# A change to a kernel

A Trainium2 kernel in raw Bass. Each change is traced through the code before it is run; then its result is given, and at the end why.

## The inputs

From the reference program:

~~~python
kernel_name = 'mk_conv_preact_d2_conv_nchw256_r4_9e6244'
_drawn_inputs = setup_inputs
def setup_inputs(seed: int=0):
    np.random.seed(seed)
    _w = jnp.asarray
    def _rec_inputs():
        import jax
        import jax.numpy as jnp
        _gk = jax.random.key(seed)
        x = -0.000125 + 0.9999 * jax.random.normal(jax.random.fold_in(_gk, 1), (2, 64, 64, 64), jnp.float32)
        return x
    x = _rec_inputs()
    def _L0_conv_setup():
        import jax, jax.numpy as jnp
        import numpy as np
        B, N, D = (2, 64, 64)
        key = jax.random.key(seed)
        ks = jax.random.split(key, 9)
        s = 1.0 / np.sqrt(D)
        return {'pair_repr': jax.random.normal(ks[0], (B, N, N, D), dtype=jnp.float32), 'Wa': jax.random.uniform(ks[1], (D, D), jnp.float32, -s, s), 'ba': jax.random.uniform(ks[2], (D,), jnp.float32, -s, s), 'Wb': jax.random.uniform(ks[3], (D, D), jnp.float32, -s, s), 'bb': jax.random.uniform(ks[4], (D,), jnp.float32, -s, s), 'Wg': jax.random.uniform(ks[5], (D, D), jnp.float32, -s, s), 'bg': jax.random.uniform(ks[6], (D,), jnp.float32, -s, s), 'Wo': jax.random.uniform(ks[7], (D, D), jnp.float32, -s, s), 'bo': jax.random.uniform(ks[8], (D,), jnp.float32, -s, s)}
    _L0_conv_all = _L0_conv_setup()
    _L0_conv_in = {k: v for k, v in _L0_conv_all.items() if k in ('Wa', 'ba', 'Wb', 'bb', 'Wg', 'bg', 'Wo', 'bo')}
    del _L0_conv_all
    def _L1_conv_setup():
        import jax, jax.numpy as jnp
        import numpy as np
        from jax import lax
        B, C, H, W = (8, 64, 32, 32)
        KS = 4
        key = jax.random.key(seed)
        x = jax.random.normal(key, (B, C, H, W), dtype=jnp.float32)
        k1 = jnp.array([1.0, 3.0, 3.0, 1.0], dtype=jnp.float32)
        k2 = jnp.outer(k1, k1)
        k2 = k2 / k2.sum() * 4.0
        filt = jnp.broadcast_to(k2[None, None, :, :], (C, 1, KS, KS)).astype(jnp.float32)
        return {'x': x, 'filt': filt}
    _L1_conv_all = _L1_conv_setup()
    _L1_conv_in = {k: v for k, v in _L1_conv_all.items() if k in ('filt',)}
    del _L1_conv_all
    return {'x': x, 'L0_conv_Wa': _L0_conv_in['Wa'], 'L0_conv_ba': _L0_conv_in['ba'], 'L0_conv_Wb': _L0_conv_in['Wb'], 'L0_conv_bb': _L0_conv_in['bb'], 'L0_conv_Wg': _L0_conv_in['Wg'], 'L0_conv_bg': _L0_conv_in['bg'], 'L0_conv_Wo': _L0_conv_in['Wo'], 'L0_conv_bo': _L0_conv_in['bo'], 'L1_conv_filt': _L1_conv_in['filt']}
def setup_inputs(seed=0):
    import zlib
    import numpy as np
    out = dict(_drawn_inputs(seed))
    spreads = {}
    factors = {}
    for name, (base, spread) in spreads.items():
        noise = np.random.default_rng([zlib.crc32(name.encode()), seed]).standard_normal(out[name].shape)
        drawn = base * np.exp(spread * noise) if base else spread * noise
        out[name] = jnp.asarray(drawn.astype(out[name].dtype))
    for name, factor in factors.items():
        out[name] = (out[name] * factor).astype(out[name].dtype)
    return out
~~~

## The kernel

This version passes the check below.

~~~python
import numpy as np
import concourse.bass as bass
from concourse import mybir
from contextlib import ExitStack
WAVES = 4
ROWS = 8
CH = 4
TAPS = 16
def place():
    p = np.arange(128)
    return p // 8, p % 8
def mask_columns():
    p = np.arange(128)
    c, q = place()
    average = (c[:, None] // 2 == c[None, :] // 2) / 16.0
    above = (p[:, None] == p[None, :] + 1) & (q[None, :] != 7)
    bottom = average * (q == 7)[None, :]
    return [m.astype(np.float32) for m in (average, np.eye(128), above, bottom)]
def parameter_columns(Wa, ba, Wb, bb, Wg, bg, Wo, bo, filt):
    order = (8 * np.arange(8)[None, :] + np.arange(8)[:, None]).reshape(64)
    wa = np.concatenate([Wa[:, order]] * 2, axis=0)
    wg, wb, wo = (np.concatenate([m] * 2, axis=0) for m in (Wg, Wb, Wo))
    cols = np.tile(np.stack([ba[order], bg], axis=1), (2, 1))
    rows = np.tile(np.concatenate([bb, bo])[None, :], (128, 1))
    channel = 16 * np.arange(WAVES)[None, :] + place()[0][:, None]
    taps = filt.reshape(64, TAPS)[channel].reshape(128, WAVES * TAPS)
    return [wa, wg, wb, wo, cols, rows, taps]
def preact_pair_mix_blur(nc, x, params, out):
    fp32 = mybir.dt.float32
    ALU = mybir.AluOpType
    ACT = mybir.ActivationFunctionType
    B, C, H, D = x.shape
    UNITS = 2 * WAVES
    LAST = WAVES - 1
    EPS = 1e-5
    def slab_view(image, w, b):
        return image[b, 16 * w:16 * w + 16, :, :].rearrange("c (q r) d -> (c q) (r d)", r=ROWS)
    ctx = ExitStack()
    with ctx:
        def sb(name, shape):
            return ctx.enter_context(nc.sbuf_tensor(name, shape, fp32))
        def pb(name, shape):
            return ctx.enter_context(nc.psum_tensor(name, shape, fp32))
        def sem(name):
            return ctx.enter_context(nc.semaphore(name))
        par = sb("par", [128, params.shape[1]])
        ends = np.cumsum([0, 128, 128, 128, 128, 64, 64, 64, 64, 2, 2 * D, WAVES * TAPS]).tolist()
        average, ident, above, bottom, W_A, W_G, W_B, W_O, bcol, brow, ftap = (
            par[:, a:b] for a, b in zip(ends, ends[1:]))
        MASKS = ends[2]
        bb = brow[:, 0:D].rearrange("p (b n d) -> p b n d", b=1, n=1)
        bo = brow[:, D:2 * D].rearrange("p (n d) -> p n d", n=1)
        ftap = ftap.rearrange("p (w a b) -> p w a b", w=WAVES, a=4)
        xs = sb("xs", [128, WAVES, 2, ROWS, D])
        gn = sb("gn", [128, WAVES, ROWS, 2, D])
        xb = sb("xb", [128, WAVES, 2, ROWS, D])
        rt = sb("rt", [128, WAVES, ROWS * 128])
        at = sb("at", [128, 2, 2, CH, D])
        bsb = sb("bsb", [128, 2, 2, CH, D])
        gate = sb("gate", [128, 2, 2, 256])
        zt = sb("zt", [128, WAVES, ROWS * 128])
        x1 = sb("x1", [128, WAVES, 2, ROWS + 1, D + 1])
        x1b = sb("x1b", [128, ROWS, D])
        y = sb("y", [128, WAVES, 2, ROWS, D])
        prod = sb("prod", [128, 2, 2, ROWS, D])
        part = sb("part", [128, 2, WAVES, 2, 6])
        mv = sb("mv", [128, 2, WAVES, 2, 2])
        minus = sb("minus", [128, 2, 2, WAVES, 2])
        nmu = minus[:, :, 0, :, :]
        dev = sb("dev", [128, 2, WAVES, 2])
        square = sb("square", [128, 2, WAVES, 2])
        veps = sb("veps", [128, 2, WAVES, 2])
        rstd = sb("rstd", [128, 2, WAVES, 2])
        coef = sb("coef", [128, WAVES, 2, 5])
        terms = sb("terms", [128, WAVES, 2, 5])
        beta = coef[:, :, :, 4]
        taps = terms[:, :, 0, 0:4]
        tsum = sb("tsum", [128, WAVES])
        diag = sb("diag", [128, 4, 128])
        half = sb("half", [128, 4])
        warm = sb("warm", [128, 1])
        zeros = sb("zeros", [128, 128])
        ps_ag = pb("ps_ag", [128, 2, 512])
        ps_ab = pb("ps_ab", [128, 2, 512])
        ps_ot = pb("ps_ot", [128, 2, 512])
        ps_f = pb("ps_f", [128, 512])
        ps_s = pb("ps_s", [128, 512])
        last_acc = ps_ab[:, 1, :].rearrange("p (r d) -> p r d", d=D)
        MEANS, SQUARES, COPY = 0, 16, 24
        def below(w):
            return (ps_ot[:, 0, 0:2 * D] if w == LAST else ps_f[:, 0:2 * D]).rearrange("p (b d) -> p b d", b=2)
        masks_in, params_in = sem("masks_in"), sem("params_in")
        xs_in = [[sem(f"xs_in{w}_{b}") for b in range(2)] for w in range(WAVES)]
        stored = sem("stored")
        half_set, zeros_set = sem("half_set"), sem("zeros_set")
        dve_step, pool_step = sem("dve_step"), sem("pool_step")
        to_stat, stat_done, veps_ready = sem("to_stat"), sem("stat_done"), sem("veps_ready")
        minus_ready = sem("minus_ready")
        rstd_done, gn0_ready, gn_ready, xb_ready = sem("rstd_done"), sem("gn0_ready"), sem("gn_ready"), sem("xb_ready")
        t_done, rt_ready, rt0_dve = sem("t_done"), sem("rt_ready"), sem("rt0_dve")
        a_done, at_ready = sem("a_done"), sem("at_ready")
        b_done, bsb_ready = sem("b_done"), sem("bsb_ready")
        g_done, gate_ready = sem("g_done"), sem("gate_ready")
        ab_done, zt_ready = sem("ab_done"), sem("zt_ready")
        o_done, x1_ready = sem("o_done"), sem("x1_ready")
        taps_ready, diag_ready, nt_ready = sem("taps_ready"), sem("diag_ready"), sem("nt_ready")
        pad_ready, halo_done, halo_ready = sem("pad_ready"), sem("halo_done"), sem("halo_ready")
        coef_ready, prod_ready = sem("coef_ready"), sem("prod_ready")
        base0_ready, base1_ready = sem("base0_ready"), sem("base1_ready")
        right_ready = sem("right_ready")
        add_done, y_dve = sem("add_done"), sem("y_dve")
        last_base, last_sum, last_shift = sem("last_base"), sem("last_sum"), sem("last_shift")
        block = ctx.enter_context(nc.Block())
        XJOBS = [range(0, 1), range(1, 2), range(2, 4)]
        X1JOB = len(XJOBS)
        def nth(job, step):
            return 2 * job + step + 1
        def job_of(tile, job):
            k, ws = (0, XJOBS[job]) if job < X1JOB else (1, range(job - X1JOB, job - X1JOB + 1))
            cols = tile[:, k, ws.start:ws.stop]
            return cols.rearrange("p w b -> p (w b)") if len(cols.shape) == 3 else cols.rearrange("p w b s -> p (w b) s")
        def both_of(job):
            k, ws = (0, XJOBS[job]) if job < X1JOB else (1, range(job - X1JOB, job - X1JOB + 1))
            return minus[:, k, :, ws.start:ws.stop, :].rearrange("p s w b -> p s (w b)")
        def columns(job):
            return 2 * len(XJOBS[job]) if job < X1JOB else 2
        def unit_of(wave, n):
            return wave.rearrange("p (r t n x) -> p n t r x", r=ROWS, t=2, n=2)[:, n]
        def by_row(half):
            return half.rearrange("p t (r x) -> p t r x", r=ROWS)
        def rows_of(wave, n):
            return wave.rearrange("p (i r q) -> p i r q", r=ROWS, q=8)[:, :, 4 * n:4 * n + 4, :]
        def by_image(bank):
            return bank.rearrange("p (r i q) -> p i r q", r=4, q=8)
        @block.sync
        def _(sp):
            def load(w, b):
                sp.dma_start(xs[:, w, b, :, :].rearrange("p r d -> p (r d)"),
                             slab_view(x, w, b)).then_inc(xs_in[w][b], 16)
            load(0, 0)
            load(0, 1)
            sp.dma_start(par[:, 0:MASKS], params[:, 0:MASKS]).then_inc(masks_in, 16)
            sp.dma_start(par[:, MASKS:], params[:, MASKS:]).then_inc(params_in, 16)
            for w in range(1, WAVES):
                for b in range(2):
                    load(w, b)
            def store(w, b):
                sp.dma_start(slab_view(out, w, b),
                             y[:, w, b, :, :].rearrange("p r d -> p (r d)")).then_inc(stored, 16)
            for w in range(LAST):
                for b in range(2):
                    sp.wait_ge(add_done, 2 * w + b + 1)
                    store(w, b)
            for b in range(2):
                sp.wait_ge(y_dve, b + 1)
                store(LAST, b)
            sp.wait_ge(stored, 16 * 2 * WAVES)
        @block.gpsimd
        def _(pool):
            own_steps = [0]
            def link(ins):
                own_steps[0] += 1
                ins.then_inc(pool_step, 1)
                pool.wait_ge(pool_step, own_steps[0])
            def inverse_root(job):
                pool.wait_ge(veps_ready, job + 1)
                nc.gpsimd.tensor_tensor(job_of(rstd, job), job_of(veps, job), half[:, 0:columns(job)],
                                        ALU.pow).then_inc(rstd_done, 1)
            def filter_coefs(w):
                inverse_root(X1JOB + w)
                pool.wait_ge(rstd_done, X1JOB + w + 1)
                pool.wait_ge(nt_ready, w + 1)
                last = nc.gpsimd.tensor_tensor(
                    coef[:, w, :, :], terms[:, w, :, :],
                    rstd[:, 1, w, :].rearrange("p (b o) -> p b o", o=1).broadcast_to([128, 2, 5]), ALU.mult)
                if w < LAST:
                    link(last)
                    last = nc.gpsimd.tensor_scalar(coef[:, w, :, 0], coef[:, w, :, 0], 1.0, 1.0, ALU.add, ALU.mult)
                last.then_inc(coef_ready, 1)
            def filter_base(w):
                pool.wait_ge(coef_ready, w + 1)
                nc.gpsimd.tensor_scalar(y[:, w, 0, :, :], x1[:, w, 0, 0:ROWS, 0:D], coef[:, w, 0, 0:1], beta[:, w, 0:1],
                                        ALU.mult, ALU.add).then_inc(base0_ready, 1)
            def normalise(w):
                for b in range(2):
                    last = nc.gpsimd.tensor_scalar(gn[:, w, :, b, :], xs[:, w, b, :, :], nmu[:, 0, w, b:b + 1],
                                                   rstd[:, 0, w, b:b + 1], ALU.add, ALU.mult)
                last.then_inc(gn_ready, 1)
            def add_bo(w):
                for b in range(2):
                    pool.wait_ge(xs_in[w][b], 16)
                    nc.gpsimd.tensor_tensor(xb[:, w, b, :, :], xs[:, w, b, :, :],
                                            bo.broadcast_to([128, ROWS, D]), ALU.add).then_inc(xb_ready, 1)
            def add_product(w, b, k):
                n = 2 * w + b
                pool.wait_ge(prod_ready, 2 * n + k + 1)
                return nc.gpsimd.tensor_tensor(y[:, w, b, :, :], y[:, w, b, :, :], prod[:, n % 2, k, :, :], ALU.add)
            def add_products(w, b):
                pool.wait_ge(right_ready, 2 * w + b + 1)
                link(add_product(w, b, 0))
                add_product(w, b, 1).then_inc(add_done, 1)
            nc.gpsimd.memset(half[:], -0.5).then_inc(half_set, 1)
            pool.wait_ge(half_set, 1)
            inverse_root(0)
            pool.wait_ge(params_in, 16)
            pool.wait_ge(gn0_ready, 2)
            add_bo(0)
            inverse_root(1)
            pool.wait_ge(rstd_done, 2)
            normalise(1)
            add_bo(1)
            pool.wait_ge(taps_ready, 1)
            for k in range(4):
                last = nc.gpsimd.tensor_scalar(diag[:, k, :], ident, taps[:, LAST, k:k + 1], 0.0, ALU.mult, ALU.add)
            last.then_inc(diag_ready, 1)
            add_bo(2)
            inverse_root(2)
            pool.wait_ge(rstd_done, 3)
            normalise(2)
            normalise(3)
            add_bo(3)
            filter_coefs(0)
            filter_base(0)
            add_products(0, 0)
            add_products(0, 1)
            filter_coefs(1)
            filter_base(1)
            add_products(1, 0)
            add_products(1, 1)
            filter_coefs(2)
            filter_base(2)
            filter_coefs(LAST)
            add_products(2, 0)
            pool.wait_ge(right_ready, 6)
            add_product(2, 1, 0).then_inc(add_done, 1)
        @block.scalar
        def _(act):
            act.wait_ge(half_set, 1)
            nc.scalar.activation(warm[:], half[:, 0:1], ACT.Sigmoid)
            def transposed_out(w, n):
                act.wait_ge(t_done, 2 * w + n + 1)
                nc.scalar.activation(rows_of(rt[:, w, :], n), by_image(ps_ot[:, n, :]), ACT.Copy).then_inc(rt_ready, 1)
            def a_out(g):
                act.wait_ge(a_done, g + 1)
                if g >= 2:
                    act.wait_ge(ab_done, g - 1)
                nc.scalar.activation(at[:, g % 2, :, :, :].rearrange("p b c j -> p b (c j)"), ps_ag[:, :, 0:256],
                                     ACT.Identity, bias=bcol[:, 0:1]).then_inc(at_ready, 1)
            def gate_out(g):
                act.wait_ge(g_done, g + 1)
                if g >= 2:
                    act.wait_ge(zt_ready, g - 1)
                nc.scalar.activation(gate[:, g % 2, :, :], ps_ag[:, :, 256:512], ACT.Sigmoid, bias=bcol[:, 1:2]).then_inc(gate_ready, 1)
            def halo_out(w):
                act.wait_ge(halo_done, w + 1)
                nc.scalar.activation(x1[:, w, :, ROWS, 0:D], below(w), ACT.Copy).then_inc(halo_ready, 1)
                act.wait_ge(minus_ready, X1JOB + w + 1)
                nc.scalar.activation(x1[:, w, :, :, D],
                                     nmu[:, 1, w, :].rearrange("p (b r) -> p b r", r=1).broadcast_to([128, 2, ROWS + 1]),
                                     ACT.Copy, scale=-1.0).then_inc(pad_ready, 1)
                nc.scalar.activation(terms[:, w, :, 4], nmu[:, 1, w, :], ACT.Copy,
                                     scale=tsum[:, w:w + 1]).then_inc(nt_ready, 1)
            def filter_base1(w):
                act.wait_ge(coef_ready, w + 1)
                if w >= 1:
                    act.wait_ge(right_ready, 2 * w)
                nc.scalar.activation(ps_f[:].rearrange("p (r d) -> p r d", d=D), x1[:, w, 1, 0:ROWS, 0:D], ACT.Identity,
                                     bias=beta[:, w, 1:2], scale=coef[:, w, 1, 0:1]).then_inc(base1_ready, 1)
            def filter_product(w, b, k):
                n = 2 * w + b
                act.wait_ge(coef_ready, w + 1)
                act.wait_ge(halo_ready, w + 1)
                if n >= 2:
                    act.wait_ge(add_done, n - 1)
                nc.scalar.activation(prod[:, n % 2, k, :, :], x1[:, w, b, 1:ROWS + 1, k:D + k], ACT.Copy,
                                     scale=coef[:, w, b, k + 2:k + 3]).then_inc(prod_ready, 1)
            transposed_out(0, 0)
            act.wait_ge(params_in, 16)
            for g in range(UNITS):
                w, n = divmod(g, 2)
                a_out(g)
                if n == 0:
                    if w >= 2:
                        halo_out(w - 2)
                    gate_out(g)
                    if w >= 2:
                        filter_product(w - 2, 0, 0)
                else:
                    if w >= 2:
                        filter_product(w - 2, 0, 1)
                    if w + 1 < WAVES:
                        transposed_out(w + 1, 0)
                        transposed_out(w + 1, 1)
                    gate_out(g)
                    if w >= 2:
                        filter_base1(w - 2)
                        filter_product(w - 2, 1, 0)
                        filter_product(w - 2, 1, 1)
            halo_out(LAST - 1)
            act.wait_ge(x1_ready, 2 * LAST + 1)
            nc.scalar.activation(last_acc, x1[:, LAST, 0, 0:ROWS, 0:D], ACT.Copy,
                                 scale=taps[:, LAST, 0:1]).then_inc(last_base, 1)
            filter_product(LAST - 1, 0, 0)
            filter_product(LAST - 1, 0, 1)
            halo_out(LAST)
            filter_base1(LAST - 1)
            act.wait_ge(nt_ready, WAVES)
            act.wait_ge(add_done, 2 * LAST - 2)
            nc.scalar.activation(prod[:, 1, 1, :, :], x1[:, LAST, 0, 1:ROWS + 1, 0:D], ACT.Identity,
                                 bias=terms[:, LAST, 0, 4:5], scale=taps[:, LAST, 2:3]).then_inc(last_shift, 1)
            filter_product(LAST - 1, 1, 0)
            act.wait_ge(coef_ready, WAVES)
            nc.scalar.activation(x1b[:], x1[:, LAST, 1, 0:ROWS, 0:D], ACT.Identity,
                                 bias=beta[:, LAST, 1:2]).then_inc(last_base, 1)
        @block.vector
        def _(dve):
            steps = [0]
            def link(ins):
                steps[0] += 1
                ins.then_inc(dve_step, 1)
                dve.wait_ge(dve_step, steps[0])
            def x_part(w, b):
                dve.wait_ge(xs_in[w][b], 16)
                return nc.vector.bn_stats(part[:, 0, w, b, :], xs[:, w, b, :, :].rearrange("p r d -> p (r d)"))
            def x1_part(w, b):
                dve.wait_ge(x1_ready, 2 * w + b + 1)
                ins = nc.vector.bn_stats(part[:, 1, w, b, :], x1[:, w, b, 0:ROWS, 0:D])
                if b == 1:
                    link(ins)
            def aggregate(job):
                for n in range(columns(job)):
                    last = nc.vector.bn_aggr(job_of(mv, job)[:, n, :], job_of(part, job)[:, n, :])
                last.then_inc(to_stat, 1)
            def deviation(job):
                n = columns(job)
                mean = ps_s[:, MEANS:MEANS + n]
                dve.wait_ge(stat_done, nth(job, 0))
                nc.vector.tensor_scalar(both_of(job), ps_s[:, MEANS:MEANS + 16].rearrange("p (s n) -> p s n", s=2)[:, :, 0:n],
                                        -1.0, None, ALU.mult).then_inc(minus_ready, 1)
                nc.vector.tensor_tensor(job_of(dev, job), job_of(mv, job)[:, :, 0], mean, ALU.subtract)
                link(nc.vector.tensor_tensor(ps_s[:, COPY:COPY + n], job_of(mv, job)[:, :, 0], mean, ALU.subtract))
                nc.vector.tensor_tensor(job_of(square, job), job_of(dev, job), ps_s[:, COPY:COPY + n],
                                        ALU.mult).then_inc(to_stat, 1)
            def variance(job):
                n = columns(job)
                dve.wait_ge(stat_done, nth(job, 1))
                nc.vector.scalar_tensor_tensor(job_of(veps, job), ps_s[:, SQUARES:SQUARES + n], EPS, both_of(job)[:, 1, :],
                                               ALU.add, ALU.subtract).then_inc(veps_ready, 1)
            def b_out(g):
                dve.wait_ge(b_done, g + 1)
                if g >= 2:
                    dve.wait_ge(ab_done, g - 1)
                nc.vector.tensor_tensor(
                    bsb[:, g % 2, :, :, :],
                    ps_ab[:, :, 256:512].rearrange("p b (c l) -> p b c l", l=D),
                    bb.broadcast_to([128, 2, CH, D]), ALU.add).then_inc(bsb_ready, 1)
            def z_out(g):
                w, n = divmod(g, 2)
                dve.wait_ge(gate_ready, g + 1)
                dve.wait_ge(ab_done, g + 1)
                nc.vector.tensor_tensor(unit_of(zt[:, w, :], n), by_row(ps_ab[:, :, 0:256]), by_row(gate[:, g % 2, :, :]),
                                        ALU.mult).then_inc(zt_ready, 1)
            def x1_out(w, b):
                if b == 0:
                    dve.wait_ge(o_done, w + 1)
                dve.wait_ge(xb_ready, 2 * w + b + 1)
                nc.vector.tensor_tensor(x1[:, w, b, 0:ROWS, 0:D], ps_ot[:, b, :].rearrange("p (r d) -> p r d", d=D),
                                        xb[:, w, b, :, :], ALU.add).then_inc(x1_ready, 1)
            def filter_right(w, b):
                dve.wait_ge((base0_ready, base1_ready)[b], w + 1)
                dve.wait_ge(pad_ready, w + 1)
                base = (y[:, w, 0, :, :], ps_f[:].rearrange("p (r d) -> p r d", d=D))[b]
                nc.vector.scalar_tensor_tensor(y[:, w, b, :, :], x1[:, w, b, 0:ROWS, 1:D + 1], coef[:, w, b, 1:2], base,
                                               ALU.mult, ALU.add).then_inc(right_ready, 1)
            def filter_right_both(w):
                dve.wait_ge(base1_ready, w + 1)
                dve.wait_ge(halo_ready, w + 1)
                acc = ps_f[:].rearrange("p (r d) -> p r d", d=D)
                link(nc.vector.scalar_tensor_tensor(acc, x1[:, w, 1, 0:ROWS, 1:D + 1], coef[:, w, 1, 1:2], acc,
                                                    ALU.mult, ALU.add))
                nc.vector.scalar_tensor_tensor(y[:, w, 1, :, :], x1[:, w, 1, 1:ROWS + 1, 1:D + 1], coef[:, w, 1, 3:4], acc,
                                               ALU.mult, ALU.add).then_inc(right_ready, 1)
            def last_tap(k):
                row, col = k // 2, k % 2
                link(nc.vector.scalar_tensor_tensor(last_acc, x1[:, LAST, 0, row:ROWS + row, col:D + col],
                                                    taps[:, LAST, k:k + 1], last_acc, ALU.mult, ALU.add))
            nc.vector.memset(zeros[:], 0.0).then_inc(zeros_set, 1)
            for b in range(2):
                last = x_part(0, b)
            link(last)
            aggregate(0)
            deviation(0)
            variance(0)
            dve.wait_ge(rstd_done, 1)
            dve.wait_ge(minus_ready, 1)
            for n in range(2):
                for b in range(2):
                    last = nc.vector.tensor_scalar(gn[:, 0, 4 * n:4 * n + 4, b, :], xs[:, 0, b, 4 * n:4 * n + 4, :],
                                                   nmu[:, 0, 0, b:b + 1], rstd[:, 0, 0, b:b + 1], ALU.add, ALU.mult)
                last.then_inc(gn0_ready, 1)
            x_part(1, 0)
            dve.wait_ge(t_done, 2)
            nc.vector.tensor_copy(rows_of(rt[:, 0, :], 1), by_image(ps_ot[:, 1, :])).then_inc(rt0_dve, 1)
            link(x_part(1, 1))
            aggregate(1)
            x_part(2, 0)
            deviation(1)
            dve.wait_ge(params_in, 16)
            for b in range(2):
                nc.vector.tensor_copy(terms[:, :, b, 0:4].rearrange("p w (a b) -> p w a b", b=2), ftap[:, :, 1:4:2, 1:4:2])
            nc.vector.tensor_reduce(tsum[:], ftap[:, :, 1:4:2, 1:4:2], mybir.AxisListType.XY, ALU.add).then_inc(taps_ready, 1)
            dve.wait_ge(taps_ready, 1)
            for g in range(UNITS):
                w, n = divmod(g, 2)
                if g == 0:
                    variance(1)
                    b_out(0)
                    x_part(2, 1)
                    x_part(3, 0)
                    z_out(0)
                elif g == 1:
                    link(x_part(3, 1))
                    b_out(1)
                    aggregate(2)
                    z_out(1)
                elif n == 0:
                    job = 2 if g == 2 else X1JOB + w - 2
                    deviation(job)
                    variance(job)
                    b_out(g)
                    x1_out(w - 1, 0)
                    x1_out(w - 1, 1)
                    z_out(g)
                    if w >= 2:
                        filter_right(w - 2, 0)
                else:
                    b_out(g)
                    x1_part(w - 1, 0)
                    if w == LAST:
                        z_out(g)
                    x1_part(w - 1, 1)
                    aggregate(X1JOB + w - 1)
                    if w < LAST:
                        z_out(g)
                    if w >= 2:
                        filter_right(w - 2, 1)
            job = X1JOB + LAST
            x1_out(LAST, 0)
            deviation(job - 1)
            x1_out(LAST, 1)
            variance(job - 1)
            x1_part(LAST, 0)
            x1_part(LAST, 1)
            aggregate(job)
            deviation(job)
            filter_right(LAST - 1, 0)
            variance(job)
            dve.wait_ge(last_base, 1)
            dve.wait_ge(pad_ready, WAVES)
            last_tap(1)
            dve.wait_ge(halo_ready, WAVES)
            last_tap(3)
            filter_right_both(LAST - 1)
            dve.wait_ge(last_shift, 1)
            link(nc.vector.tensor_tensor(last_acc, last_acc, prod[:, 1, 1, :, :], ALU.add))
            dve.wait_ge(rstd_done, job + 1)
            nc.vector.scalar_tensor_tensor(y[:, LAST, 0, :, :], last_acc, rstd[:, 1, LAST, 0:1], x1[:, LAST, 0, 0:ROWS, 0:D],
                                           ALU.mult, ALU.add).then_inc(y_dve, 1)
            dve.wait_ge(last_base, 2)
            dve.wait_ge(last_sum, 1)
            nc.vector.scalar_tensor_tensor(y[:, LAST, 1, :, :], ps_ag[:, 0, :].rearrange("p (r d) -> p r d", d=D),
                                           rstd[:, 1, LAST, 1:2], x1b[:], ALU.mult, ALU.add).then_inc(y_dve, 1)
        @block.tensor
        def _(pe):
            def idle_products(n, bank=ps_ab[:, 0, :]):
                for _ in range(n):
                    nc.tensor.matmul(bank[:, 0:128], zeros[:], zeros[:], start=True, stop=True)
            def stat_product(job, step):
                n = columns(job)
                pe.wait_ge(to_stat, nth(job, step))
                if step == 0:
                    if job >= 1:
                        pe.wait_ge(veps_ready, job)
                    nc.tensor.matmul(ps_s[:, MEANS:MEANS + 16].rearrange("p (s n) -> p s n", s=2)[:, :, 0:n], average,
                                     job_of(mv, job).rearrange("p n s -> p s n"), start=True,
                                     stop=True).then_inc(stat_done, 1)
                else:
                    pe.wait_ge(minus_ready, job + 1)
                    nc.tensor.matmul(ps_s[:, SQUARES:SQUARES + n], average, job_of(square, job), start=True,
                                     stop=True).then_inc(stat_done, 1)
            def transposes(w, n):
                if w == 0:
                    pe.wait_ge(gn0_ready, n + 1)
                else:
                    pe.wait_ge(gn_ready, w)
                    if w >= 2:
                        pe.wait_ge(x1_ready, 2 * w - 2)
                for r in range(4):
                    last = nc.tensor.matmul(
                        ps_ot[:, n, 128 * r:128 * r + 128].rearrange("p (x t q) -> p t x q", t=2, q=8),
                        gn[:, w, 4 * n + r, :, :].rearrange("p b d -> p (b d)"),
                        ident.rearrange("p (t x q) -> p t x q", t=2, q=8), start=True, stop=True, is_transpose=True)
                last.then_inc(t_done, 1)
            def unit_images(g, b, t):
                w, n = divmod(g, 2)
                return rt[64 * b:64 * b + 64, w, 512 * n:512 * n + 512].rearrange(
                    "p (c t r q) -> p t c r q", c=CH, t=2, q=8)[:, t]
            def product_a(g):
                w = g // 2
                if g == 0:
                    pe.wait_ge(rt0_dve, 1)
                pe.wait_ge(rt_ready, 2 * w + 1)
                if g >= 1:
                    pe.wait_ge(gate_ready, g)
                for b in range(2):
                    for t in range(2):
                        last = nc.tensor.matmul(
                            ps_ag[64 * t:64 * t + 64, b, 0:256].rearrange("p (c j) -> p c j", c=CH),
                            W_A[64 * b:64 * b + 64, :],
                            unit_images(g, b, t).rearrange("p c r q -> p c (r q)"), start=True, stop=True)
                last.then_inc(a_done, 1)
            def product_b(g):
                if g >= 1:
                    pe.wait_ge(zt_ready, g)
                for c in range(CH):
                    for b in range(2):
                        for t in range(2):
                            last = nc.tensor.matmul(
                                ps_ab[64 * t:64 * t + 64, b, 256 + 64 * c:320 + 64 * c],
                                unit_images(g, b, t)[:, c].rearrange("p r q -> p (r q)"), W_B[64 * b:64 * b + 64, :],
                                start=True, stop=True)
                last.then_inc(b_done, 1)
            def product_g(g):
                pe.wait_ge(at_ready, g + 1)
                for b in range(2):
                    for t in range(2):
                        m = 64 * (b ^ t)
                        last = nc.tensor.matmul(
                            ps_ag[m:m + 64, t, 256:512].rearrange("p (r c q) -> p c r q", r=ROWS, q=8),
                            W_G[64 * b:64 * b + 64, :], unit_images(g, b, t), start=True, stop=True)
                last.then_inc(g_done, 1)
            def product_ab(g):
                pe.wait_ge(at_ready, g + 1)
                pe.wait_ge(bsb_ready, g + 1)
                for c in range(CH):
                    for b in range(2):
                        for t in range(2):
                            m, k = 64 * (b ^ t), slice(64 * t, 64 * t + 64)
                            last = nc.tensor.matmul(
                                ps_ab[m:m + 64, t, 0:256].rearrange("p (r c q) -> p c r q", r=ROWS, q=8)[:, c],
                                bsb[k, g % 2, b, c, :],
                                at[k, g % 2, b, c, :].rearrange("p (r q) -> p r q", q=8), start=True, stop=True)
                last.then_inc(ab_done, 1)
            def product_o(w):
                pe.wait_ge(zt_ready, 2 * w + 2)
                if w == LAST:
                    pe.wait_ge(x1_ready, 2 * LAST)
                else:
                    pe.wait_ge(rt_ready, 2 * w + 3)
                for r in range(ROWS):
                    for h in range(2):
                        for t in range(2):
                            last = nc.tensor.matmul(
                                ps_ot[64 * t:64 * t + 64, h ^ t, 64 * r:64 * r + 64],
                                zt[64 * h:64 * h + 64, w, 128 * r + 64 * t:128 * r + 64 * t + 64],
                                W_O[64 * h:64 * h + 64, :], start=True, stop=True)
                last.then_inc(o_done, 1)
            def halo(w):
                pe.wait_ge(x1_ready, 2 * w + 2)
                pe.wait_ge(to_stat, nth(X1JOB + w, 0))
                if 1 <= w < LAST:
                    pe.wait_ge(right_ready, 2 * w)
                mean = mv[:, 1, w, :, 0].rearrange("p (b d) -> p b d", d=1).broadcast_to([128, 2, D])
                nc.tensor.matmul(below(w), above, x1[:, w, :, 0, 0:D], start=True, stop=False)
                nc.tensor.matmul(below(w), bottom, mean, start=False, stop=True).then_inc(halo_done, 1)
            def last_product(k):
                row, col = k // 2, k % 2
                return nc.tensor.matmul(ps_ag[:, 0, :].rearrange("p (r d) -> p r d", d=D), diag[:, k, :],
                                        x1[:, LAST, 1, row:ROWS + row, col:D + col], start=(k == 0), stop=(k == 3))
            pe.wait_ge(zeros_set, 1)
            idle_products(10)
            pe.wait_ge(masks_in, 16)
            stat_product(0, 0)
            idle_products(2)
            stat_product(0, 1)
            idle_products(7)
            transposes(0, 0)
            transposes(0, 1)
            idle_products(4)
            pe.wait_ge(params_in, 16)
            for g in range(UNITS):
                w, n = divmod(g, 2)
                product_a(g)
                if g == 0:
                    stat_product(1, 0)
                    product_b(g)
                    stat_product(1, 1)
                    product_g(g)
                    product_ab(g)
                elif n == 0:
                    job = 2 if g == 2 else X1JOB + w - 2
                    stat_product(job, 0)
                    if w >= 2:
                        halo(w - 2)
                    product_b(g)
                    stat_product(job, 1)
                    product_o(w - 1)
                    product_g(g)
                    product_ab(g)
                else:
                    product_b(g)
                    if w + 1 < WAVES:
                        transposes(w + 1, 0)
                        transposes(w + 1, 1)
                    product_g(g)
                    product_ab(g)
            idle_products(2, ps_ot[:, 0, :])
            product_o(LAST)
            stat_product(X1JOB + LAST - 1, 0)
            halo(LAST - 1)
            stat_product(X1JOB + LAST - 1, 1)
            idle_products(4)
            pe.wait_ge(diag_ready, 1)
            pe.wait_ge(gate_ready, UNITS)
            pe.wait_ge(x1_ready, 2 * WAVES)
            last_product(0)
            stat_product(X1JOB + LAST, 0)
            halo(LAST)
            stat_product(X1JOB + LAST, 1)
            pe.wait_ge(pad_ready, WAVES)
            last_product(1)
            pe.wait_ge(halo_ready, WAVES)
            last_product(2)
            last_product(3).then_inc(last_sum, 1)
def kernel(x, L0_conv_Wa, L0_conv_ba, L0_conv_Wb, L0_conv_bb, L0_conv_Wg, L0_conv_bg, L0_conv_Wo, L0_conv_bo,
           L1_conv_filt):
    import concourse.bacc as _bacc
    from concourse.bass_utils import run_bass_kernel_spmd as _run
    given = [np.asarray(a) for a in (L0_conv_Wa, L0_conv_ba, L0_conv_Wb, L0_conv_bb, L0_conv_Wg, L0_conv_bg,
                                     L0_conv_Wo, L0_conv_bo, L1_conv_filt)]
    arrays = {
        "x": np.ascontiguousarray(x),
        "params": np.ascontiguousarray(np.concatenate(mask_columns() + parameter_columns(*given), axis=1)),
    }
    nc = _bacc.Bacc("TRN2", target_bir_lowering=False, num_devices=1)
    args = [nc.dram_tensor(n, a.shape, mybir.dt.from_np(a.dtype), kind="ExternalInput").ap()
            for n, a in arrays.items()]
    out = nc.dram_tensor("out", arrays["x"].shape, mybir.dt.float32, kind="ExternalOutput").ap()
    preact_pair_mix_blur(nc, *args, out)
    return _run(nc, [arrays], core_ids=[0]).results[0]["out"]
~~~

## The check

Each version is built for the chip and then run in the instruction-level simulator with its race detector on. The run must end, and the outputs must be finite and agree with the reference within bounds. A version can fail by a data race, a semaphore race, a deadlock, NaN or inf, wrong values, a read of memory that it has not written, or a refusal by the build. The simulator fills memory that was never written with NaN and refuses most reads of bytes that still belong to an earlier tile. The race detector takes semaphore waits and drains, with what follows from them, as order. Queue order serves between TensorE's matmuls and transposes, except in the row-tile case below; on another engine it does not order a compute instruction's write after an earlier compute instruction's read, whatever the distance. It also counts as data races, when nothing orders them, two engines on one PSUM bank and 32-partition quadrant, reads included; two matmuls from different row tiles of one tiling mode into one bank and quadrant; and two Pool instructions in which different Q7 cores both read or both write the same 16 partitions, the cores being counted from each operand's start partition. A wait on an engine's compute instruction covers its earlier compute instructions. Most reads of SBUF or PSUM bytes last written under another tensor's name are refused, padding included.

## Change 1, to the kernel above

~~~diff
--- before.py
+++ after.py
@@ -352,7 +352,7 @@
                     dve.wait_ge(ab_done, g - 1)
                 nc.vector.tensor_tensor(
                     bsb[:, g % 2, :, :, :],
-                    ps_ab[:, :, 256:512].rearrange("p b (c l) -> p b c l", l=D),
+                    ps_ot[:, :, 0:256].rearrange("p b (c l) -> p b c l", l=D),
                     bb.broadcast_to([128, 2, CH, D]), ALU.add).then_inc(bsb_ready, 1)
             def z_out(g):
                 w, n = divmod(g, 2)
@@ -400,28 +400,31 @@
                 last.then_inc(gn0_ready, 1)
             x_part(1, 0)
             dve.wait_ge(t_done, 2)
-            nc.vector.tensor_copy(rows_of(rt[:, 0, :], 1), by_image(ps_ot[:, 1, :])).then_inc(rt0_dve, 1)
+            for n in range(2):
+                nc.vector.tensor_copy(rows_of(rt[:, 0, :], 1)[:, 8 * n:8 * n + 8],
+                                      by_image(ps_ot[:, 1, :])[:, 8 * n:8 * n + 8]).then_inc(rt0_dve, 1)
             link(x_part(1, 1))
             aggregate(1)
-            x_part(2, 0)
-            deviation(1)
-            dve.wait_ge(params_in, 16)
-            for b in range(2):
-                nc.vector.tensor_copy(terms[:, :, b, 0:4].rearrange("p w (a b) -> p w a b", b=2), ftap[:, :, 1:4:2, 1:4:2])
-            nc.vector.tensor_reduce(tsum[:], ftap[:, :, 1:4:2, 1:4:2], mybir.AxisListType.XY, ALU.add).then_inc(taps_ready, 1)
-            dve.wait_ge(taps_ready, 1)
             for g in range(UNITS):
                 w, n = divmod(g, 2)
                 if g == 0:
+                    b_out(0)
+                    deviation(1)
                     variance(1)
-                    b_out(0)
+                    x_part(2, 0)
+                    z_out(0)
                     x_part(2, 1)
+                elif g == 1:
+                    b_out(1)
                     x_part(3, 0)
-                    z_out(0)
-                elif g == 1:
                     link(x_part(3, 1))
-                    b_out(1)
                     aggregate(2)
+                    dve.wait_ge(params_in, 16)
+                    for b in range(2):
+                        nc.vector.tensor_copy(terms[:, :, b, 0:4].rearrange("p w (a b) -> p w a b", b=2),
+                                              ftap[:, :, 1:4:2, 1:4:2])
+                    nc.vector.tensor_reduce(tsum[:], ftap[:, :, 1:4:2, 1:4:2], mybir.AxisListType.XY,
+                                            ALU.add).then_inc(taps_ready, 1)
                     z_out(1)
                 elif n == 0:
                     job = 2 if g == 2 else X1JOB + w - 2
@@ -493,8 +496,7 @@
                     pe.wait_ge(gn0_ready, n + 1)
                 else:
                     pe.wait_ge(gn_ready, w)
-                    if w >= 2:
-                        pe.wait_ge(x1_ready, 2 * w - 2)
+                    pe.wait_ge(bsb_ready, 2 * w)
                 for r in range(4):
                     last = nc.tensor.matmul(
                         ps_ot[:, n, 128 * r:128 * r + 128].rearrange("p (x t q) -> p t x q", t=2, q=8),
@@ -506,10 +508,6 @@
                 return rt[64 * b:64 * b + 64, w, 512 * n:512 * n + 512].rearrange(
                     "p (c t r q) -> p t c r q", c=CH, t=2, q=8)[:, t]
             def product_a(g):
-                w = g // 2
-                if g == 0:
-                    pe.wait_ge(rt0_dve, 1)
-                pe.wait_ge(rt_ready, 2 * w + 1)
                 if g >= 1:
                     pe.wait_ge(gate_ready, g)
                 for b in range(2):
@@ -520,13 +518,20 @@
                             unit_images(g, b, t).rearrange("p c r q -> p c (r q)"), start=True, stop=True)
                 last.then_inc(a_done, 1)
             def product_b(g):
-                if g >= 1:
-                    pe.wait_ge(zt_ready, g)
+                w, n = divmod(g, 2)
+                if g == 0:
+                    pe.wait_ge(rt0_dve, 1)
+                elif g == 1:
+                    pe.wait_ge(rt0_dve, 2)
+                    pe.wait_ge(bsb_ready, 1)
+                elif n == 1:
+                    pe.wait_ge(x1_ready, 2 * w)
+                pe.wait_ge(rt_ready, 2 * w + 1)
                 for c in range(CH):
                     for b in range(2):
                         for t in range(2):
                             last = nc.tensor.matmul(
-                                ps_ab[64 * t:64 * t + 64, b, 256 + 64 * c:320 + 64 * c],
+                                ps_ot[64 * t:64 * t + 64, b, 64 * c:64 * c + 64],
                                 unit_images(g, b, t)[:, c].rearrange("p r q -> p (r q)"), W_B[64 * b:64 * b + 64, :],
                                 start=True, stop=True)
                 last.then_inc(b_done, 1)
@@ -542,6 +547,8 @@
             def product_ab(g):
                 pe.wait_ge(at_ready, g + 1)
                 pe.wait_ge(bsb_ready, g + 1)
+                if g >= 1:
+                    pe.wait_ge(zt_ready, g)
                 for c in range(CH):
                     for b in range(2):
                         for t in range(2):
@@ -553,10 +560,7 @@
                 last.then_inc(ab_done, 1)
             def product_o(w):
                 pe.wait_ge(zt_ready, 2 * w + 2)
-                if w == LAST:
-                    pe.wait_ge(x1_ready, 2 * LAST)
-                else:
-                    pe.wait_ge(rt_ready, 2 * w + 3)
+                pe.wait_ge(bsb_ready, UNITS if w == LAST else 2 * w + 3)
                 for r in range(ROWS):
                     for h in range(2):
                         for t in range(2):
@@ -590,30 +594,23 @@
             pe.wait_ge(params_in, 16)
             for g in range(UNITS):
                 w, n = divmod(g, 2)
+                product_b(g)
                 product_a(g)
                 if g == 0:
                     stat_product(1, 0)
-                    product_b(g)
                     stat_product(1, 1)
-                    product_g(g)
-                    product_ab(g)
                 elif n == 0:
                     job = 2 if g == 2 else X1JOB + w - 2
                     stat_product(job, 0)
                     if w >= 2:
                         halo(w - 2)
-                    product_b(g)
                     stat_product(job, 1)
                     product_o(w - 1)
-                    product_g(g)
-                    product_ab(g)
-                else:
-                    product_b(g)
-                    if w + 1 < WAVES:
-                        transposes(w + 1, 0)
-                        transposes(w + 1, 1)
-                    product_g(g)
-                    product_ab(g)
+                elif w + 1 < WAVES:
+                    transposes(w + 1, 0)
+                    transposes(w + 1, 1)
+                product_g(g)
+                product_ab(g)
             idle_products(2, ps_ot[:, 0, :])
             product_o(LAST)
             stat_product(X1JOB + LAST - 1, 0)
~~~

### Trace

**Step 1. The hunks in order.**
- `b_out` reads `ps_ot[:, :, 0:256]` (both `ps_ot` banks) instead of `ps_ab[:, :, 256:512]`.
- The DVE copy of `ps_ot[:, 1, :]` into `rt[:, 0]` becomes two copies of eight images each. Each increments `rt0_dve`.
- DVE order: `b_out(0)` goes before `deviation(1)`, `x_part` calls move, and the `terms`/`tsum` block moves into g == 1. `dve.wait_ge(taps_ready, 1)` is removed.
- `transposes` waits `bsb_ready >= 2w` instead of `x1_ready >= 2w-2`.
- `product_a` loses its `rt0_dve` and `rt_ready` waits.
- `product_b` writes `ps_ot` columns 0:256 of both banks. It waits on `rt0_dve`, `bsb_ready`, `x1_ready` and `rt_ready`, and drops `zt_ready`.
- `product_ab` gains `zt_ready >= g`.
- `product_o` waits `bsb_ready` 2w+3, or 8 at the end.
- PE loop: `product_b` runs before `product_a`.

**Step 2. `b_out` operands.** `ps_ot[:, :, 0:256]` viewed with l=64 is [128, 2, 4, 64], the shape of `bsb[:, g % 2]`. It is one PSUM input plus an SBUF `bb`, which is legal for VectorE. `product_b` writes `ps_ot[64t.., b, 64c:64c+64]` for c = 0..3, which covers exactly those columns. The `bb` part of `par` needs `params_in`. DVE reaches it through `b_done`, since PE waits `params_in` before the loop.

**Step 3. The split copy, as data.** `rows_of(rt[:, 0, :], 1)` is indexed by image i = 0..15, rows 4..7 and q. Slice 0:8 gives images 0..7, which are `rt` columns 0..511. `unit_images(0, ...)` reads `rt[..., 512*0:512]`, so after `rt0_dve >= 1` and `rt_ready >= 1` (the ACT copy of rows 0..3) its data are complete. `unit_images(1, ...)` needs columns 512..1023, and `product_b(1)` waits `rt0_dve >= 2`. So the values read by the matmuls are ready.

**Step 4. The split copy, as a PSUM reader.** The question is what keeps `product_b(0)` off bank 1 of `ps_ot` while the second copy still reads it. `by_image` views the bank as (r i q) with r=4, 16 images, q=8. The second copy therefore reads columns 128r+64 to 128r+127: 64..127, 192..255, 320..383 and 448..511 of `ps_ot[:, 1]`, on all 128 partitions.

`product_b(0)` with b=1 writes `ps_ot[64t:64t+64, 1, 64c:64c+64]`, columns 0..255 of the same bank on all four quadrants. For c=1 and c=3 these are the very bytes the second copy reads.

PE's waits before those matmuls are `t_done`-producing work in its own queue, `params_in >= 16`, `rt0_dve >= 1` and `rt_ready >= 1`:
- `rt0_dve` reaches 1 when the first DVE copy ends, and the second copy comes after it.
- `rt_ready >= 1` comes from ACT's `transposed_out(0, 0)`, which waits only `t_done >= 1`.
- `params_in` is a DMA.

None of them follows the second copy. DVE's second copy waits `t_done >= 2`, which precedes `product_b(0)`, and nothing makes it precede the write. The value 2 of `rt0_dve` is first awaited in `product_b(1)`, after the writes. A write after read on the same bytes is left open. The Trainium skill's PSUM page says a TensorE write and a VectorE access in one bank and quadrant at once is a collision, so even disjoint columns would need the order. In the version before, the g = 0 products wrote `ps_ag` and `ps_ab`, and PE waited on the whole copy.

**Step 5. Bank 0 at g = 0.** `rt_ready >= 1` covers ACT's read of `ps_ot[:, 0]`, so b=0 of `product_b(0)` is ordered. Only bank 1 is exposed.

**Step 6. Later `ps_ot` turns.**
- g=1: `bsb_ready >= 1` frees the banks from `b_out(0)`.
- `transposes(1, ...)` waits `bsb_ready >= 2`, after `b_out(1)`.
- g=2: `rt_ready >= 3` is `transposed_out(1, 1)`, so both banks are read out. `product_o(0)` waits `bsb_ready >= 3`.
- g=3: `x1_ready >= 2` covers `x1_out(0, 0)` and `x1_out(0, 1)`, and `transposes(2, ...)` waits `bsb_ready >= 4`.
- g=6: `rt_ready >= 7`. g=7: `x1_ready >= 6`.
- Idle products into `ps_ot[:, 0]` follow `product_ab(7)`, which waited `bsb_ready >= 8`.

These all close.

**Step 7. Row tiles.** `product_b` puts row tile b into bank b only. `product_o` puts row tile h into bank h^t at partitions 64t. Between them stand the `bsb_ready` waits, which imply `b_done`, and in the other direction `x1_ready`, which implies `o_done`. No pair from different row tiles is left open here.

**Step 8. `ps_ab` and `rt`.** `product_ab(g)` overwrites columns 0:256 after `zt_ready >= g`, so `z_out(g-1)` is over. `product_a(g)` follows `product_b(g)` on PE, whose waits come first in that queue, so the dropped waits still hold for it.

**Step 9. Deadlock check.** At g=0, `b_out(0)` needs `b_done` 1, which needs only the copies. `stat_product(1, 0)` needs `to_stat` 3 from `aggregate(1)`, ahead of `b_out(0)`. `stat_product(1, 1)` needs `deviation(1)`, which follows `b_out(0)`. `gn_ready` 1 needs `inverse_root(1)` after `variance(1)`, with no tie to `taps_ready`. At g=1 the transposes need `b_out(1)`, which follows `z_out(0)`, and that needs `ab_done` 1, issued earlier. Pool then waits `taps_ready`, which DVE sets before `z_out(1)` without needing Pool. No cycle appears.

**Step 10. Moved `terms` block.** Its readers are Pool's `diag` after `taps_ready >= 1` and ACT's `tsum` use much later. ACT's later reads follow DVE's `minus_ready` increments, so they are ordered too.

**Step 11. Weighing.** One fault stands: at g = 0 PE writes `ps_ot[:, 1, 0:256]` with no order after the second DVE copy's read of that bank. It is missing on every schedule, because no semaphore path exists, and a detector working from waits would report it near the start of the run. Wrong values in `rt` columns 512..1023 could follow from the same cause, but the race is met first. The forecast is a data race.

Verdict before the run: it fails with a data race (chance of passing: 4 in 100).

### Result

The version failed with a data race.

~~~text
PsumBankConflict: PSUM bank conflict (core 0): PE WRITE(ps_ot) and the earlier DVE READ(ps_ot) both use PSUM bank 5, partitions 0-31, and nothing orders them: the earlier instruction is DVE instruction #17 and engine PE is only synchronized with DVE instructions through #16.
Prior Instruction I-351 : DVE TensorCopy out=[dt.float32@rt_set+544:[[4096, 128], [64, 8], [1, 32]]] in=[dt.float32@ps_ot_set+576:[[1024, 128], [8, 8], [128, 4], [1, 8]]]  update:S[rt0_dve]++1
Current Instruction I-598 :  PE Matmult out=[dt.float32@ps_ot_set+512:[[1024, 64], [1, 64]]] in=[dt.float32@par_set+62208:[[962, 64], [1, 64]], dt.float32@rt_set+262144:[[4096, 64], [1, 64]]] start_tensor_calc=True stop_tensor_calc=True tile_size=(64, 64) tile_position=(64, 0) 
~~~

## Trying a fix

Step 4 found this. DVE instruction #17, I-351, is the second `rt0_dve` copy, reading `ps_ot` bank 5; I-598 is `product_b(0)` writing there, while PE is synchronized only through #16. The write needs a wait for both copies, so the g == 0 count must be 2.

~~~diff
--- before.py
+++ after.py
@@ -521,5 +521,5 @@
                 w, n = divmod(g, 2)
                 if g == 0:
-                    pe.wait_ge(rt0_dve, 1)
+                    pe.wait_ge(rt0_dve, 2)
                 elif g == 1:
                     pe.wait_ge(rt0_dve, 2)
~~~

Each copy adds 1 to `rt0_dve`, so 2 is reached only when both have read `ps_ot[:, 1]`. Both copies need only `t_done >= 2`, produced before `product_b(0)`, so no cycle arises. The split copies, the move of the B product into `ps_ot` and the new order stay. Later turns of `ps_ot` are ordered by `bsb_ready`, `rt_ready` and `x1_ready`. The remaining risk is a fault hidden behind the first, which a recount did not find. Chance of passing: 93 in 100.

The patched version passed the check.

The pass confirms the cause and shows no second fault behind it; the patched version was not run on a chip. The patch cures the fault. It gives up the early start that the split copy allowed: the b = 0 matmuls write bank 0 alone, yet now wait for both copies too, as does `product_a(0)` behind them in the queue. The g == 1 line `pe.wait_ge(rt0_dve, 2)` is now redundant and could go.

## Why change 1 failed

The bank and quadrant rule decides it, as the message and the Trainium skill's PSUM page state it. Before the change one copy raised `rt0_dve` once, so the value 1 covered the whole read, and PE next wrote `ps_ot` in `transposes(1, 0)`. A chip could be harmed too: accesses that coincide raise `PSUM_COLLISION` and can return wrong data, and late reads could return product values.

The trace in hindsight. Step 4 decided it, and its note that disjoint columns still need order fits the reported pair, which is disjoint. Step 3 rightly kept the data question apart: columns 0 to 511 of `rt` are complete once `rt0_dve` and `rt_ready` are both 1. Step 10's list of readers is short: Pool's `filter_coefs`, DVE's `last_tap` and ACT's first activation for `last_base` and the one for `last_shift` read `terms` too, all after waits that cover the moved block. The first run stopped at bank 1 and could not test steps 6 to 10. The patched version passed with those later turns unchanged, which agrees with their closings.

To carry over. When a copy out of PSUM is split so that its consumer can start on the first half, and the consumer's output moves into the bank being copied, check that its wait covers the last read of that bank in the quadrants it writes, as well as the data it needs.
